# Splitting the edge-destination one-hot table by degree column block and moving it, with its source, to other SBUF addresses

A Trainium2 kernel in raw Bass, reviewed for correctness before it was run.

## The reference

~~~python
import numpy as np
import jax
import jax.numpy as jnp
def _softmax(x, axis=-1):
    return jax.nn.softmax(x, axis=axis)
def _gelu(x):
    return jax.nn.gelu(x, approximate=True)
def _silu(x):
    return jax.nn.silu(x)
def _sigmoid(x):
    return jax.nn.sigmoid(x)
def _layernorm(x, axis=-1, eps=1e-05):
    m = jnp.mean(x, axis=axis, keepdims=True)
    v = jnp.var(x, axis=axis, keepdims=True)
    return (x - m) / jnp.sqrt(v + eps)
def _scatter_add(tgt, idx, src, axis=0):
    return tgt.at[idx].add(src)
def _segment_sum(src, seg, n):
    return jax.ops.segment_sum(src, seg, n)
kernel_name = 'mk_gnn_preln_d2_gnn_r8_20d13c'
def setup_inputs(seed: int=0):
    np.random.seed(seed)
    _w = jnp.asarray
    def _rec_inputs():
        import jax
        import jax.numpy as jnp
        _gk = jax.random.key(seed)
        x = -6.985e-05 + 0.9998 * jax.random.normal(jax.random.fold_in(_gk, 1), (1250, 512), jnp.float32)
        src = jax.random.randint(jax.random.fold_in(_gk, 2), (20000,), 0, 1250, jnp.int32)
        dst = jax.random.randint(jax.random.fold_in(_gk, 3), (20000,), 0, 1250, jnp.int32)
        _o = jnp.argsort(dst, stable=True)
        src = src[_o]
        dst = dst[_o]
        return (x, src, dst)
    x, src, dst = _rec_inputs()
    def _L0_gnn_setup():
        import jax, jax.numpy as jnp
        import numpy as np
        B = 32
        MAXN = 256
        HEADS = 8
        DH = 64
        M = 256
        D = 512
        EPS = 1e-05
        KEPS = 1e-06
        def _batchnorm(x, g, b):
            mu = jnp.mean(x, axis=0)
            var = jnp.mean((x - mu) ** 2, axis=0)
            return (x - mu) * jax.lax.rsqrt(var + EPS) * g + b
        def _forward(x, batch, edge_index, norm1_g, norm1_b, norm2_g, norm2_b, W_conv, b_conv, Wq, Wk, Wv, Wo, proj):
            N = x.shape[0]
            E = edge_index.shape[1]
            h = x
            xn = _batchnorm(x, norm1_g, norm1_b)
            msg = xn[edge_index[0]]
            agg = jax.ops.segment_sum(msg, edge_index[1], num_segments=N)
            deg = jax.ops.segment_sum(jnp.ones((E,), x.dtype), edge_index[1], num_segments=N)
            agg = agg / jnp.maximum(deg, 1.0)[:, None]
            conv_out = jax.nn.relu(agg @ W_conv + b_conv)
            counts = jax.ops.segment_sum(jnp.ones((N,), jnp.int32), batch, num_segments=B)
            offsets = jnp.concatenate([jnp.zeros((1,), jnp.int32), jnp.cumsum(counts)[:-1]])
            pos = jnp.arange(N, dtype=jnp.int32) - offsets[batch]
            h_dense = jnp.zeros((B, MAXN, D), x.dtype).at[batch, pos].set(h)
            mask = jnp.zeros((B, MAXN), bool).at[batch, pos].set(True)
            def heads(t, W):
                return (t @ W).reshape(B, MAXN, HEADS, DH).transpose(0, 2, 1, 3)
            q, k, v = (heads(h_dense, Wq), heads(h_dense, Wk), heads(h_dense, Wv))
            scale = DH ** (-0.25)
            def phi(t, is_query):
                t = t * scale
                u = jnp.einsum('bhnd,md->bhnm', t, proj)
                diag = 0.5 * jnp.sum(t * t, axis=-1, keepdims=True)
                if is_query:
                    m_ = jnp.max(u, axis=-1, keepdims=True)
                else:
                    m_ = jnp.max(u, axis=(-2, -1), keepdims=True)
                return jnp.exp(u - diag - jax.lax.stop_gradient(m_)) / np.sqrt(M) + KEPS
            qf = phi(q, True)
            kf = phi(k, False) * mask[:, None, :, None]
            vm = v * mask[:, None, :, None]
            kv = jnp.einsum('bhnm,bhnd->bhmd', kf, vm)
            z = 1.0 / (jnp.einsum('bhnm,bhm->bhn', qf, kf.sum(axis=2)) + KEPS)
            attn = jnp.einsum('bhnm,bhmd->bhnd', qf, kv) * z[..., None]
            attn = attn.transpose(0, 2, 1, 3).reshape(B, MAXN, D) @ Wo
            h_attn = attn[batch, pos]
            return _batchnorm(conv_out + h_attn + h, norm2_g, norm2_b)
        key = jax.random.key(seed)
        ks = jax.random.split(key, 10)
        sizes = 1024 + np.arange(B) * 131 % 1025
        N = int(sizes.sum())
        E = N * 8
        batch = jnp.asarray(np.repeat(np.arange(B), sizes), dtype=jnp.int32)
        edge_index = jax.random.randint(ks[0], (2, E), 0, N, dtype=jnp.int32)
        s = 1.0 / np.sqrt(D)
        return {'x': jax.random.normal(ks[1], (N, D), jnp.float32), 'batch': batch, 'edge_index': edge_index, 'norm1_g': jnp.ones((D,), jnp.float32), 'norm1_b': jnp.zeros((D,), jnp.float32), 'norm2_g': jnp.ones((D,), jnp.float32), 'norm2_b': jnp.zeros((D,), jnp.float32), 'W_conv': jax.random.normal(ks[2], (D, D), jnp.float32) * s, 'b_conv': jnp.zeros((D,), jnp.float32), 'Wq': jax.random.normal(ks[3], (D, D), jnp.float32) * s, 'Wk': jax.random.normal(ks[4], (D, D), jnp.float32) * s, 'Wv': jax.random.normal(ks[5], (D, D), jnp.float32) * s, 'Wo': jax.random.normal(ks[6], (D, D), jnp.float32) * s, 'proj': jax.random.normal(ks[7], (M, DH), jnp.float32)}
    _L0_gnn_all = _L0_gnn_setup()
    _L0_gnn_in = {k: v for k, v in _L0_gnn_all.items() if k in ('norm1_g', 'norm1_b', 'norm2_g', 'norm2_b', 'W_conv', 'b_conv', 'Wq', 'Wk', 'Wv', 'Wo', 'proj')}
    del _L0_gnn_all
    def _L1_gnn_setup():
        import jax, jax.numpy as jnp
        import numpy as np
        BN_EPS = 1e-05
        def batch_norm(h, gamma, beta):
            mu = jnp.mean(h, axis=0)
            var = jnp.var(h, axis=0)
            return (h - mu) * jax.lax.rsqrt(var + BN_EPS) * gamma + beta
        key = jax.random.key(seed)
        ks = jax.random.split(key, 6)
        N, E, dim = (6250, 200000, 512)
        hidden = dim * 2
        x = jax.random.normal(ks[0], (N, dim), dtype=jnp.float32)
        edge_index = jax.random.randint(ks[1], (2, E), 0, N, dtype=jnp.int64)
        s1 = 1.0 / np.sqrt(dim)
        s2 = 1.0 / np.sqrt(hidden)
        return {'x': x, 'edge_index': edge_index, 'eps': jnp.float32(0.0), 'W1': jax.random.uniform(ks[2], (dim, hidden), jnp.float32, -s1, s1), 'b1': jnp.zeros((hidden,), jnp.float32), 'g1': jnp.ones((hidden,), jnp.float32), 'be1': jnp.zeros((hidden,), jnp.float32), 'W2': jax.random.uniform(ks[3], (hidden, dim), jnp.float32, -s2, s2), 'b2': jnp.zeros((dim,), jnp.float32), 'g2': jnp.ones((dim,), jnp.float32), 'be2': jnp.zeros((dim,), jnp.float32)}
    _L1_gnn_all = _L1_gnn_setup()
    _L1_gnn_in = {k: v for k, v in _L1_gnn_all.items() if k in ('eps', 'W1', 'b1', 'g1', 'be1', 'W2', 'b2', 'g2', 'be2')}
    del _L1_gnn_all
    return {'x': x, 'src': src, 'dst': dst, 'L0_gnn_norm1_g': _L0_gnn_in['norm1_g'], 'L0_gnn_norm1_b': _L0_gnn_in['norm1_b'], 'L0_gnn_norm2_g': _L0_gnn_in['norm2_g'], 'L0_gnn_norm2_b': _L0_gnn_in['norm2_b'], 'L0_gnn_W_conv': _L0_gnn_in['W_conv'], 'L0_gnn_b_conv': _L0_gnn_in['b_conv'], 'L0_gnn_Wq': _L0_gnn_in['Wq'], 'L0_gnn_Wk': _L0_gnn_in['Wk'], 'L0_gnn_Wv': _L0_gnn_in['Wv'], 'L0_gnn_Wo': _L0_gnn_in['Wo'], 'L0_gnn_proj': _L0_gnn_in['proj'], 'L1_gnn_eps': _L1_gnn_in['eps'], 'L1_gnn_W1': _L1_gnn_in['W1'], 'L1_gnn_b1': _L1_gnn_in['b1'], 'L1_gnn_g1': _L1_gnn_in['g1'], 'L1_gnn_be1': _L1_gnn_in['be1'], 'L1_gnn_W2': _L1_gnn_in['W2'], 'L1_gnn_b2': _L1_gnn_in['b2'], 'L1_gnn_g2': _L1_gnn_in['g2'], 'L1_gnn_be2': _L1_gnn_in['be2']}
def reference(x, src, dst, L0_gnn_norm1_g, L0_gnn_norm1_b, L0_gnn_norm2_g, L0_gnn_norm2_b, L0_gnn_W_conv, L0_gnn_b_conv, L0_gnn_Wq, L0_gnn_Wk, L0_gnn_Wv, L0_gnn_Wo, L0_gnn_proj, L1_gnn_eps, L1_gnn_W1, L1_gnn_b1, L1_gnn_g1, L1_gnn_be1, L1_gnn_W2, L1_gnn_b2, L1_gnn_g2, L1_gnn_be2):
    import jax
    import jax.numpy as jnp
    def _L0_gnn_ref(x, batch, edge_index, norm1_g, norm1_b, norm2_g, norm2_b, W_conv, b_conv, Wq, Wk, Wv, Wo, proj):
        import jax, jax.numpy as jnp
        import numpy as np
        B = 32
        MAXN = 256
        HEADS = 8
        DH = 64
        M = 256
        D = 512
        EPS = 1e-05
        KEPS = 1e-06
        def _batchnorm(x, g, b):
            mu = jnp.mean(x, axis=0)
            var = jnp.mean((x - mu) ** 2, axis=0)
            return (x - mu) * jax.lax.rsqrt(var + EPS) * g + b
        def _forward(x, batch, edge_index, norm1_g, norm1_b, norm2_g, norm2_b, W_conv, b_conv, Wq, Wk, Wv, Wo, proj):
            N = x.shape[0]
            E = edge_index.shape[1]
            h = x
            xn = _batchnorm(x, norm1_g, norm1_b)
            msg = xn[edge_index[0]]
            agg = jax.ops.segment_sum(msg, edge_index[1], num_segments=N)
            deg = jax.ops.segment_sum(jnp.ones((E,), x.dtype), edge_index[1], num_segments=N)
            agg = agg / jnp.maximum(deg, 1.0)[:, None]
            conv_out = jax.nn.relu(agg @ W_conv + b_conv)
            counts = jax.ops.segment_sum(jnp.ones((N,), jnp.int32), batch, num_segments=B)
            offsets = jnp.concatenate([jnp.zeros((1,), jnp.int32), jnp.cumsum(counts)[:-1]])
            pos = jnp.arange(N, dtype=jnp.int32) - offsets[batch]
            h_dense = jnp.zeros((B, MAXN, D), x.dtype).at[batch, pos].set(h)
            mask = jnp.zeros((B, MAXN), bool).at[batch, pos].set(True)
            def heads(t, W):
                return (t @ W).reshape(B, MAXN, HEADS, DH).transpose(0, 2, 1, 3)
            q, k, v = (heads(h_dense, Wq), heads(h_dense, Wk), heads(h_dense, Wv))
            scale = DH ** (-0.25)
            def phi(t, is_query):
                t = t * scale
                u = jnp.einsum('bhnd,md->bhnm', t, proj)
                diag = 0.5 * jnp.sum(t * t, axis=-1, keepdims=True)
                if is_query:
                    m_ = jnp.max(u, axis=-1, keepdims=True)
                else:
                    m_ = jnp.max(u, axis=(-2, -1), keepdims=True)
                return jnp.exp(u - diag - jax.lax.stop_gradient(m_)) / np.sqrt(M) + KEPS
            qf = phi(q, True)
            kf = phi(k, False) * mask[:, None, :, None]
            vm = v * mask[:, None, :, None]
            kv = jnp.einsum('bhnm,bhnd->bhmd', kf, vm)
            z = 1.0 / (jnp.einsum('bhnm,bhm->bhn', qf, kf.sum(axis=2)) + KEPS)
            attn = jnp.einsum('bhnm,bhmd->bhnd', qf, kv) * z[..., None]
            attn = attn.transpose(0, 2, 1, 3).reshape(B, MAXN, D) @ Wo
            h_attn = attn[batch, pos]
            return _batchnorm(conv_out + h_attn + h, norm2_g, norm2_b)
        return _forward(x, batch, edge_index, norm1_g, norm1_b, norm2_g, norm2_b, W_conv, b_conv, Wq, Wk, Wv, Wo, proj)
    def _L1_gnn_ref(x, edge_index, eps, W1, b1, g1, be1, W2, b2, g2, be2):
        import jax, jax.numpy as jnp
        import numpy as np
        BN_EPS = 1e-05
        def batch_norm(h, gamma, beta):
            mu = jnp.mean(h, axis=0)
            var = jnp.var(h, axis=0)
            return (h - mu) * jax.lax.rsqrt(var + BN_EPS) * gamma + beta
        N = x.shape[0]
        src, dst = (edge_index[0], edge_index[1])
        agg = jax.ops.segment_sum(x[src], dst, num_segments=N)
        h = (1.0 + eps) * x + agg
        h = jax.nn.relu(batch_norm(h @ W1 + b1, g1, be1))
        h = h @ W2 + b2
        h = jax.nn.relu(batch_norm(h, g2, be2))
        return x + h
    edge_index = jnp.stack([src, dst])
    batch0 = jnp.zeros((1250,), jnp.int32)
    h = jnp.maximum(_layernorm(x, axis=-1), 0.0)
    x = x + _L0_gnn_ref(h, batch0, edge_index, L0_gnn_norm1_g, L0_gnn_norm1_b, L0_gnn_norm2_g, L0_gnn_norm2_b, L0_gnn_W_conv, L0_gnn_b_conv, L0_gnn_Wq, L0_gnn_Wk, L0_gnn_Wv, L0_gnn_Wo, L0_gnn_proj)
    h = jnp.maximum(_layernorm(x, axis=-1), 0.0)
    x = x + _L1_gnn_ref(h, edge_index, L1_gnn_eps, L1_gnn_W1, L1_gnn_b1, L1_gnn_g1, L1_gnn_be1, L1_gnn_W2, L1_gnn_b2, L1_gnn_g2, L1_gnn_be2)
    return x
_drawn_inputs = setup_inputs
def setup_inputs(seed=0):
    import zlib
    import numpy as np
    out = dict(_drawn_inputs(seed))
    spreads = {'L0_gnn_norm1_g': (1.0, 0.2),
     'L0_gnn_norm1_b': (0.0, 0.1),
     'L0_gnn_norm2_g': (1.0, 0.2),
     'L0_gnn_norm2_b': (0.0, 0.1),
     'L0_gnn_b_conv': (0.0, 0.1),
     'L1_gnn_b1': (0.0, 2.0),
     'L1_gnn_g1': (1.0, 0.2),
     'L1_gnn_be1': (0.0, 0.394),
     'L1_gnn_b2': (0.0, 2.0),
     'L1_gnn_g2': (1.0, 0.2),
     'L1_gnn_be2': (0.0, 0.307)}
    factors = {'L0_gnn_Wq': 29.768,
     'L0_gnn_Wk': 3.614,
     'L0_gnn_Wv': 29.464,
     'L0_gnn_Wo': 29.856,
     'L0_gnn_proj': 32.568}
    for name, (base, spread) in spreads.items():
        noise = np.random.default_rng([zlib.crc32(name.encode()), seed]).standard_normal(out[name].shape)
        drawn = base * np.exp(spread * noise) if base else spread * noise
        out[name] = jnp.asarray(drawn.astype(out[name].dtype))
    for name, factor in factors.items():
        out[name] = (out[name] * factor).astype(out[name].dtype)
    return out
~~~

## The kernel before

This version passed the check below.

Parts that the change does not touch are left out, as marked.

~~~python
from contextlib import ExitStack
import concourse.bass as bass
from concourse import mybir
F32 = mybir.dt.float32
F32R = mybir.dt.float32r
F16 = mybir.dt.float16
F8 = mybir.dt.float8e4
I32 = mybir.dt.int32
U8 = mybir.dt.uint8
ALU = mybir.AluOpType
ACT = mybir.ActivationFunctionType
AX = mybir.AxisListType
P = 128
KIB = 1024
N, D, HID, E = 1250, 512, 1024, 20000
HEADS, DH, M, MAXN = 8, 64, 256, 256
LN_EPS = BN_EPS = 1e-5
KEPS = 1e-6
T = 10
L = N // T
FB = D // P
HB = HID // P
EROW = E // L
GRAN = 32
GPR = EROW // GRAN
REACH = 8
WIDE = (GPR - 1 + REACH) * GRAN
W = 50
NW = N // W
LANE = 10
LANES = N // LANE
LPW = W // LANE
CPL = T * LANE
CODES = LPW * CPL
CHUNKS = REACH * GRAN // P
JOBS = LPW * CHUNKS
FAR = 2
PAD_DST = 2000
TILE_BASE = 1500
COLS = [(0, 450), (450, 400), (850, 400)]
NC = len(COLS)
Y_TILES = [(0, 1), (1, 2), (2, 4), (4, 6), (6, 8), (8, 10)]
Y_PIECES = [(a * L, b * L) for a, b in Y_TILES]
Y_OF = [next(j for j, (a, b) in enumerate(Y_TILES) if a <= i < b) for i in range(T)]
TILE_SHIFT, TILE_MUL = 17, 1049
assert all(d * TILE_MUL >> TILE_SHIFT == d // L for d in range(N))
assert L * T == N and W * NW == N and LANE * LANES == N and CODES <= 512 and EROW * L == E and GPR * GRAN == EROW
assert JOBS * CPL == FAR * CODES and PAD_DST >= N + LANE and LANES == L
PARAMS = [("n1g", FB), ("n1b", FB), ("n2g", FB), ("n2b", FB), ("bc", FB),
          ("b1", HB), ("g1", HB), ("be1", HB), ("b2", FB), ("g2", FB), ("be2", FB)]
NPAR = sum(n for _, n in PARAMS)
# ... lines 52 to 54 left out
SLOTS = [s.split() for s in (
# ... lines 56 to 59 left out
SQ_AT, SPLIT_AT, H_AT, EDGES_OF_AT = 4, 7, 7, 10
SPARE = {"start": 18, "chosen": 7, "hT0": 3, "hT1": 2, "hT2": 3}
ROWS_AFTER = {0: (4,), 1: (5, 6), 2: (7,), 3: (8, 9)}
LONE_FROM = 8
COUNT_BANK = [t % 2 if t < LONE_FROM else 0 for t in range(NW)]
COUNT_PREV = [max((u for u in range(t) if COUNT_BANK[u] == COUNT_BANK[t]), default=None) for t in range(NW)]
LAST_IN_1 = max(t for t in range(NW) if COUNT_BANK[t])
assert len(SLOTS) == NW + 1
LAST = "A31 F2 D2 A02 A12 A22 A32 A33".split()
LAST_COLS = {"A32": (850, 300), "A33": (1150, 100)}
def unit_cols(name):
    return LAST_COLS.get(name, COLS[min(int(name[2]), NC - 1)])
A1_FIRST = [(f, c) for f in (0, 1) for c in range(NC)]
A1_REST = [(f, c) for c in range(NC) for f in (2, 3)]
FIRST_TILES = 2
PAIR_BANKS = {f"UK{g}": (2, 3) for g in range(4)} | {f"{u}{g}": (4, 5) for g in range(4) for u in ("UQ", "QT")}
LONE_BANKS = {name: bank for bank, names in enumerate((
# ... lines 77 to 80 left out
LAST_BANKS = (6, 4, 0, 1, 2, 3, 7, 5)
assert len(LAST_BANKS) == len(LAST)
def plan_banks():
# ... lines 84 to 90 left out
    for slot in SLOTS:
        for name in slot:
# ... lines 93 to 95 left out
            elif name in LONE_BANKS:
                take(name, LONE_BANKS[name])
    for name, bank in zip(LAST, LAST_BANKS):
        take(name, bank)
    for n, (f, c) in enumerate(A1_FIRST):
        take(f"B{f}{c}", n)
    take("x0", 6)
    take("x1", 7)
    for i in range(T):
        if i >= 2:
            take(f"x{i}", 6)
        take(f"g{i}", 7)
    for n, (f, c) in enumerate(A1_REST):
        take(f"B{f}{c}", n)
    n = 6
# ... lines 111 to 115 left out
    for f in range(FB):
# ... lines 117 to 119 left out
        for j in range(len(OUT_TILES) if f < FB - 1 else 0):
            take(f"out{f}{j}", 6 + (3 * f + j) % 2)
    for j, bank in enumerate(END_BANKS):
        take(f"out{FB - 1}{j}", bank)
    return place
SQ1_AT, HIGH1_AT = (20, 21), (23, 24)
RAW = [name for slot in SLOTS for name in slot if name[0] == "A"]
OUT_TILES = [(0, 4), (4, 8), (8, 10)]
END_TILES = [(0, 2), (2, 4), (4, 6), (6, 8), (8, 10)]
END_ORDER, END_BANKS, END_DVE = (1, 0, 3, 2, 4), (7, 0, 1, 2, 6), (1, 3)
# ... lines 130 to 133 left out
PLACE = plan_banks()
# ... lines 135 to 145 left out
def gnn_kernel(nc, x, src, dst, params, eps, w_conv, wq, wk, wv, wo, proj, w1, w2, out):
    with ExitStack() as ctx:
        sems = {}
        def sem(name):
            if name not in sems:
                sems[name] = ctx.enter_context(nc.semaphore(name))
            return sems[name]
        def place(name, shape, dt, kib):
            pad = nc.sbuf_tensor(name + "_at", [P, int(kib * KIB)], U8)
            pad.__enter__()
            it = nc.sbuf_tensor(name, shape, dt)
# ... lines 157 to 159 left out
            return t
        iota_code = place("iota_code", [P, CODES], F16, 0.25)
        lane_from = place("lane_from", [P, LANES], F16, 1.25)
        lane_base = place("lane_base", [1, CHUNKS * LANES], F16, 1.5)
        src_base = place("src_base", [1, CHUNKS * LANES], F16, 2)
        tile_len = place("tile_len", [1, P], F16, 2.5)
        ones16 = place("ones16", [P, P], F16, 3.25)
        zeros16 = place("zeros16", [P, 1], F16, 3.5)
        ident = place("ident", [P, P], F32, 4.5)
# ... lines 169 to 184 left out
        irregular = place("irregular", [1, 1], I32, 6.90625)
        neg_bc = place("neg_bc", [P, FB], F32, 6.9375)
        falls = place("falls", [L, 1], F16, 7)
        keys = place("keys", [L, GPR + 1], F16, 7.03125)
        n_falls = place("n_falls", [1, 1], F32, 7.0625)
        longest = place("longest", [1, 2], F32, 7.09375)
        st_row = place("st_row", [L, 2, 6], F32, 7.46875)
        att255 = place("att255", [P, FB], F32, 7.5625)
        st_f = place("st_f", [P, HB, NC + 1, 6], F32, 85.5)
        mv_f = place("mv_f", [P, HB, 2], F32, 86.84375)
        mv_row = place("mv_row", [L, T, 2], F32, 86.90625)
        bn_tmp = place("bn_tmp", [P, 2, HB], F32, 87)
        bn_s = place("bn_s", [P, HB], F32, 87.09375)
        bn_t = place("bn_t", [P, HB], F32, 87.125)
        ln_tmp = place("ln_tmp", [L, 2, T], F32, 87.15625)
        var_eps = place("var_eps", [P, HB], F32, 7.65625)
        ln_s = place("ln_s", [L, T], F32, 87.25)
        ln_b = place("ln_b", [L, T], F32, 87.3125)
        kmax1 = place("kmax1", [P, HEADS], F32, 87.4375)
        kmaxall = place("kmaxall", [P, HEADS], F32, 87.46875)
        nbk = place("nbk", [P, HEADS, 2], F32, 87.5)
        nbq = place("nbq", [P, HEADS, 2], F32, 87.5625)
        qmax = place("qmax", [P, HEADS, 2], F32, 87.625)
        zden = place("zden", [P, 2, 4], F32, 87.6875)
        diag = place("diag", [P, 2, HEADS, 2], F32, 87.75)
        AT = place("AT", [L, T, N], F16, 8)
        ATlo_all = place("ATlo", [L, T * N], F8, 32.5)
        ATlo = ATlo_all[:].rearrange("p (t n) -> p t n", t=T)
        hh = place("hh", [L, T, D], F16, 45)
        hl = place("hl", [L, T, D], F16, 55)
        hT = place("hT", [P, FB, N], F32, 65)
        ring = place("ring", [P, 2, JOBS, CPL], F16, 112.75)
        S = place("S", [P, 2, JOBS, P], F16, 116.75)
        edge = place("edge", [L, 2, WIDE], I32, 121.75)
        lane2 = place("lane2", [P, LANES * CHUNKS, 2], F16, 124.75)
        code2 = place("code2", [P, LANES * CHUNKS, 2], F16, 205.75)
        dst2 = place("dst2", [P, LANES * CHUNKS, 2], F16, 130.5)
        edges_of = place("edges_of", [P, CHUNKS, N], F16, 32.5)
        below = place("below", [L, GPR + 1, LANES], F16, 125.75)
        first = place("first", [L, GPR, P], F16, 127.25)
        src_tile = place("src_tile", [P, CHUNKS * LANES], I32, 129)
        tile16 = place("tile16", [P, CHUNKS * LANES], F16, 130)
        edge16 = place("edge16", [L, 2, WIDE], F16, 88)
        fall = place("fall", [L, EROW], F16, 89.5)
        from_row = place("from_row", [1, LANES + 1], F32, 90)
        span_row = place("span_row", [1, LANES], F32, 90.5)
        dg = place("dg", [P, 2, MAXN], F32, 134.5)
        tqk = place("tqk", [P, 2, FB, MAXN], F32, 138)
        sq = place("sq", [P, 2, FB, MAXN], F32, 146)
        wA = place("wA", [P, FB, D], F32, 154)
        wB = place("wB", [P, FB, D], F32, 162)
        vaug = place("vaug", [P, 2, HEADS, DH + 1], F32, 170)
        attn = place("attn", [P, 2, D], F32, 174.25)
        attnT = place("attnT", [P, FB, MAXN], F32, 178.25)
        HR = T
        hring = place("hring", [L, HR, D], F32, 182.25)
        x_in = [place(f"x_in{n}", [L, 2, D], F32, at) for n, at in enumerate((45, 49, 53, 57, 61))]
        def x_tile(i):
            return x_in[i // 2][:, i % 2, :]
        kf = place("kf", [P, 4, 2, M], F32, 182.25)
        qf = place("qf", [P, 2, 2, M], F32, 190.25)
        qfT = place("qfT", [P, 2, 2, MAXN], F32, 194.25)
        kv = place("kv", [P, HEADS, 2, DH + 1], F32, 198.25)
        projT = place("projT", [P, M], F32, 203.25)
        proj_d = place("proj_d", [P, 2, P], F32, 204.25)
        par_r = place("par_r", [NPAR, P], F32, 205.25)
        agg_hi = place("agg_hi", [P, FB, N], F16, 88)
        agg_lo = place("agg_lo", [P, FB, N], F16, 97.78125)
        hn = place("hn", [P, 2, FB, L], F32, 88)
        wC = place("wC", [P, FB, D], F32, 92)
        hn_hi = place("hn_hi", [P, 2, FB, L], F16, 132.5)
        hn_lo = place("hn_lo", [P, 2, FB, L], F16, 134.46875)
        wC_hi = place("wC_hi", [P, FB, D], F16, 100)
        wC_lo = place("wC_lo", [P, FB, D], F16, 104)
        raw = place("raw", [P, 2, COLS[0][1]], F32, 100)
        st_1 = place("st_1", [P, FB, T, 6], F32, 108)
        tmpr = place("tmpr", [P, 2, COLS[0][1]], F32, 109.1875)
        aggf = place("aggf", [P, 4, COLS[0][1]], F32, 130.75)
        rdb = place("rdb", [P, N], F32, 146)
        x1 = place("x1", [L, T, D], F32, 154)
        w1_s = [place(f"w1_s{half}", [P, 2, HID], F32, at) for half, at in enumerate((92, 162))]
        w1_hi = place("w1_hi", [P, FB, HID], F16, 138)
        w1_lo = place("w1_lo", [P, FB, HID], F16, 182.25)
        sq1 = place("sq1", [P, 2, HID], F32, 138)
        w2_s = [place(f"w2_s{half}", [P, HB // 2, D], F32, at) for half, at in enumerate((112.75, 120.75))]
        w2_hi = place("w2_hi", [P, HB, D], F16, 198.25)
        w2_lo = place("w2_lo", [P, HB, D], F16, 190.25)
        sq2 = place("sq2", [P, HB // 2, D], F32, 198.25)
        ssq_w, mean_w, scale_w, undo_w = ([place(f"{kind}_w{layer}", [P, 2], F32, 85 + 0.0625 * k + 0.015625 * layer)
                                          for layer in range(2)]
                                         for k, kind in enumerate(("ssq", "mean", "scale", "undo")))
        agg_terms = place("agg_terms", [P, 4], F32, 85.25)
        hring1 = place("hring1", [L, 3, D], F32, 146)
# ... lines 278 to 283 left out
        banks = [ctx.enter_context(nc.psum_tensor(f"bank{i}", [P, 512], F32)) for i in range(8)]
# ... lines 285 to 315 left out
        EDGE_LOADS = ((0, 112, WIDE), (112, L - 114, WIDE), (L - 2, 1, 2 * EROW), (L - 1, 1, EROW))
        def w_t(w):
            return w.rearrange("(k p) n -> p k n", p=P)
        ROWS = (slice(0, 112), slice(112, L))
# ... lines 320 to 333 left out
        NCONST = 10
        block = ctx.enter_context(nc.Block())
        @block.sync
        def _(sp):
# ... lines 338 to 347 left out
            for a in range(2):
                sp.dma_start(proj_d[:, :, a * DH:(a + 1) * DH], proj.rearrange("(a p) d -> p a d", p=P))\
                  .then_inc(sem("d_par"), 16)
            sp.dma_start(eps_col[:], eps.broadcast_to([P, 1])).then_inc(sem("d_par"), 16)
            load_x(sp, 3)
            load_x(sp, 4)
# ... lines 354 to 372 left out
            for f in range(FB):
                for n, j in enumerate(out_order(f)):
                    sp.wait_ge(sem("s_out"), 3 * f + n + 1)
                    for r in ROWS if f < FB - 1 else ROWS[:1]:
# ... lines 377 to 379 left out
        def _(pool):
            own = Own(pool, sem("own_pool"))
            pool.memset(ones16[:], 1.0).then_inc(sem("s_ones"), 1)
            pool.iota(lane_from[:], [[LANE, LANES]], base=0, channel_multiplier=0,
                      allow_small_or_imprecise_dtypes=True).then_inc(sem("s_from"), 1)
            pool.iota(lane_base[:], [[-LANE, LANES], [0, CHUNKS]], base=-TILE_BASE // T, channel_multiplier=0,
                      allow_small_or_imprecise_dtypes=True).then_inc(sem("s_base"), 1)
            pool.memset(src_base[:], float(TILE_BASE)).then_inc(sem("s_base"), 1)
# ... lines 388 to 392 left out
            pool.iota(granule[:], [[1, GPR]], base=0, channel_multiplier=GPR,
                      allow_small_or_imprecise_dtypes=True).then_inc(c, 1)
            pool.iota(iota_code[:], [[1, CODES]], base=0, channel_multiplier=0,
                      allow_small_or_imprecise_dtypes=True).then_inc(c, 1)
            pool.memset(minus_half[:], -0.5).then_inc(c, 1)
# ... lines 398 to 493 left out
        def _(act):
# ... lines 495 to 511 left out
            SCALE = float(DH) ** -0.25
# ... lines 513 to 707 left out
            def high_agg1(order):
                nonlocal n
                for f, ci in order:
                    c0, w = COLS[ci]
                    act.wait_ge(sem("s_agf1"), n + 1)
                    copy(agg_hi[:, f, c0:c0 + w], aggf[:, n % 4, 0:w]).then_inc(sem("s_agh1"), 1)
# ... lines 714 to 716 left out
            def z_out(b, ci):
                c0, w = COLS[ci]
                if ci == 0 and b >= 2:
                    act.wait_ge(sem("s_al"), b - 1)
# ... lines 721 to 726 left out
            def z_norm(b):
                act.wait_ge(sem("s_bnz"), b + 1)
                for c0, w in [(0, N)] if b < HB - 1 else COLS:
                    z = zr[:, b % 2, c0:c0 + w]
                    act.activation(z, z, ACT.Relu, bias=bn_t[:, b:b + 1], scale=bn_s[:, b:b + 1])\
# ... lines 732 to 739 left out
            def u_out(f, ci):
                c0, w = COLS[ci]
                ps = read_group(act, f"U{f}{ci}")
                if f == FB - 1:
# ... lines 744 to 747 left out
            def u_norm(f):
# ... lines 749 to 751 left out
                if f == FB - 1:
                    for ci in range(NC):
                        bank, turn = PLACE[f"U{f}{ci}"]
                        act.wait_ge(free[bank], turn + 1)
                for j, (t0, t1) in enumerate(out_tiles(f)):
                    if f == FB - 1 and j in END_DVE:
                        continue
# ... lines 759 to 767 left out
            u_norm(FB - 1)
            for n, j in enumerate(END_ORDER):
                act.wait_ge(sem("s_out"), 3 * (FB - 1) + n + 1)
                store(act, FB - 1, j, ROWS[1])
        @block.vector
        def _(dve):
            own = Own(dve, sem("own_dve"))
            dve.memset(edge[96:L, :, EROW:], PAD_DST).then_inc(sem("s_pad"), 1)
            dve.wait_ge(sem("d_dst"), 16 * len(EDGE_LOADS))
            own.step(dve.tensor_copy(keys[:], edge[:, 0, 0:EROW + GRAN:GRAN]))
            own.step(dve.memset(keys[0:1, 0:1], -1.0))
            dve.wait_ge(sem("s_from"), 1)
            own.step(dve.tensor_tensor(below[:], lane_from[0:L].unsqueeze(1).broadcast_to([L, GPR + 1, LANES]),
                                       keys[:].unsqueeze(2).broadcast_to([L, GPR + 1, LANES]), ALU.is_gt))
            dve.tensor_tensor(first[:, :, 0:LANES], below[:, 0:GPR, :], below[:, 1:, :], ALU.subtract)\
               .then_inc(sem("s_first"), 1)
            def row_terms(i):
                dve.tensor_scalar(ln_tmp[:, 0, i:i + 1], mv_row[:, i, 1:2], LN_EPS, None, ALU.add)
                return dve.tensor_scalar(ln_tmp[:, 1, i:i + 1], mv_row[:, i, 0:1], -1.0, None, ALU.mult)
            def row_stats(i):
                x_landed(dve, i)
                own.step(dve.bn_stats(st_row[:, i % 2, :], x_tile(i)))
                own.step(dve.bn_aggr(mv_row[:, i, :], st_row[:, i % 2, :]))
                row_terms(i).then_inc(sem("s_mv"), 1)
            for i in range(3):
                row_stats(i)
            own.step(dve.tensor_tensor(fall[:], edge[:, 0, 0:EROW], edge[:, 0, 1:EROW + 1], ALU.is_gt))
            dve.tensor_reduce(falls[:], fall[:], AX.X, ALU.max).then_inc(sem("s_falls"), 1)
            def twice(a):
                return a.unsqueeze(2).broadcast_to([P, CHUNKS * LANES, 2])
            ps = read_group(dve, "chosen1")[:, 0:CHUNKS * LANES]
            own.step(dve.tensor_scalar(tile16[:], ps, float(L // 2), 1.0 / L, ALU.subtract, ALU.mult))
            free_group(dve.scalar_tensor_tensor(lane2[:], twice(tile16[:]), float(-L), twice(ps), ALU.mult, ALU.add), "chosen1")
            ps = read_group(dve, "chosen0")[:, 0:CHUNKS * LANES]
            own.step(dve.scalar_tensor_tensor(code2[:], twice(ps), float(T), twice(tile16[:]), ALU.mult, ALU.add))
            dve.wait_ge(free[PLACE["chosen1"][0]], PLACE["chosen1"][1] + 1)
            def local_destinations():
                free_group(dve.tensor_scalar(dst2[:], twice(ps), float(TILE_BASE // T), None, ALU.add), "chosen0")
            def edges_of_destinations():
                dve.wait_ge(free[PLACE["chosen0"][0]], PLACE["chosen0"][1] + 1)
                shape = [P, LANES, LANE // 2, 2]
                for c in range(CHUNKS):
                    dve.tensor_tensor(edges_of[:, c, :].rearrange("p (h q d) -> p h q d", h=LANES, d=2),
                                      pairs(iota_code[:, 0:LANE]).unsqueeze(1).broadcast_to(shape),
                                      dst2[:].rearrange("p (h c) d -> p c h d", c=CHUNKS)[:, c].unsqueeze(2).broadcast_to(shape),
                                      ALU.is_equal).then_inc(sem("s_edges_of"), 1)
            def irregular_flag():
                ps = read_group(dve, "firsts")
                own.mark(dve.memset(from_row[:, LANES:], float(EROW * L // GRAN - 1)))
                own.mark(dve.tensor_copy(from_row[:, 0:LANES], ps[0:1, 0:LANES]))
                own.step(dve.tensor_copy(n_falls[:], ps[0:1, P:P + 1]))
                dve.sem_inc(free[PLACE["firsts"][0]], 1)
                own.step(dve.tensor_tensor(span_row[:], from_row[:, 1:], from_row[:, 0:LANES], ALU.subtract))
                own.step(dve.tensor_reduce(longest[:, 0:1], span_row[:], AX.X, ALU.max))
                own.step(dve.tensor_scalar(longest[:, 1:2], longest[:, 0:1], float(REACH - 1), None, ALU.is_gt))
                own.step(dve.tensor_tensor(irregular[:], longest[:, 1:2], n_falls[:], ALU.add))
                dve.sem_inc(sem("s_flag"), 1)
            def pairs(a):
                return a.rearrange("p (q d) -> p q d", d=2)
            def one_hots(t):
                if t >= 2:
                    dve.wait_ge(sem("s_win"), t - 1)
                jobs = slice(t * JOBS, (t + 1) * JOBS)
                for o, n, values in ((S, P, lane2), (ring, CPL, code2)):
                    shape = [P, JOBS, n // 2, 2]
                    ins = dve.tensor_tensor(o[:, t % 2].rearrange("p j (q d) -> p j q d", d=2),
                                            pairs(iota_code[:, 0:n]).unsqueeze(1).broadcast_to(shape),
                                            values[:, jobs, :].unsqueeze(2).broadcast_to(shape), ALU.is_equal)
                ins.then_inc(sem("s_hot"), 1)
            n_raw = [0]
            def attention(name):
                if name == "P":
                    ps = read_group(dve, name)
                    free_group(dve.tensor_copy(diag[:], ps[:, 0:32].rearrange("p (a n h) -> p a h n", a=2, n=2)), name)
                    dve.wait_ge(free[PLACE[name][0]], PLACE[name][1] + 1)
                elif name[:2] == "UK":
                    for j, h in enumerate(heads_of(name)):
                        ps = read_group(dve, f"{name}.{j}")
                        own.mark(dve.tensor_reduce(kmax1[:, h:h + 1], ps[:], AX.X, ALU.max))
                    own.after(own.n)
                    dve.sem_inc(sem("s_kmax"), 1)
                elif name[:2] == "MX":
# ... lines 850 to 854 left out
                    dve.scalar_tensor_tensor(nbk[:, 2 * g:2 * g + 2, :], diag[:, 1, 2 * g:2 * g + 2, :], -1.0,
                                             kmaxall[:, 2 * g:2 * g + 2].unsqueeze(2).broadcast_to([P, 2, 2]),
                                             ALU.mult, ALU.subtract).then_inc(sem("s_nbk"), 1)
                elif name[:2] == "UQ":
                    for j, h in enumerate(heads_of(name)):
                        ps = read_group(dve, f"{name}.{j}")
                        own.step(dve.tensor_reduce(qmax[:, h, :], ps[:].rearrange("p (n m) -> p n m", n=2), AX.X, ALU.max))
                        dve.scalar_tensor_tensor(nbq[:, h, :], diag[:, 0, h, :], -1.0, qmax[:, h, :],
                                                 ALU.mult, ALU.subtract).then_inc(sem("s_nbq"), 1)
                elif name[0] == "O":
# ... lines 865 to 869 left out
                    for h in range(2):
                        o = attn[:, :, (2 * g + h) * DH:(2 * g + h + 1) * DH]
                        zz = zden[:, 1, 2 * h:2 * h + 2].unsqueeze(2).broadcast_to([P, 2, DH])
                        ins = dve.tensor_tensor(o, ps[:, h, :, 0:DH], zz, ALU.mult)
                    free_group(ins, name)
                elif name[0] == "D":
                    c0, w = COLS[int(name[1])]
                    dve.wait_ge(sem("s_bn1"), 1)
                    d = rdb[:, c0:c0 + w]
# ... lines 879 to 899 left out
            def weight_low(layer, half):
                dve.wait_ge(sem(f"s_w{layer + 1}h"), half + 1)
                lo, hi, raw_w = ((w1_lo, w1_hi, w1_s), (w2_lo, w2_hi, w2_s))[layer]
                k = raw_w[half].shape[1]
                ks = slice(k * half, k * half + k)
                dve.scalar_tensor_tensor(lo[:, ks, :], raw_w[half][:], scale_w[layer][:, 0:1], hi[:, ks, :],
# ... lines 906 to 952 left out
            def further_edges(t):
                with dve.If_lt(none_r, flag_r):
# ... lines 955 to 961 left out
                    with dve.Fori(0, EROW // FAR) as i:
                        dve.wait_ge(sem("s_grp"), dve.snap(made, min_val=1, max_val=1 << 20))
                        for j in range(FAR):
                            dve.tensor_scalar(S[0:L, t % 2, j, :], iota_code[0:L, 0:P], far_src[:, bass.ds(i + j * (EROW // FAR), 1)],
                                              None, ALU.is_equal)
                            ins = dve.tensor_scalar(far_ring[:, j, :], iota_code[0:L], far_code[:, bass.ds(i + j * (EROW // FAR), 1)],
                                                    float(-CODES * t), ALU.subtract, ALU.is_equal)
                        ins.then_inc(sem("s_hotx"), 1)
                        dve.reg_add(made, made, 1)
# ... lines 971 to 1164 left out
            for f in range(FB):
                for ci in range(NC):
                    c0, w = COLS[ci]
                    bank, turn = PLACE[f"U{f}{ci}"]
                    if f < FB - 1:
# ... lines 1170 to 1200 left out
        def _(pe):
            def mm(o, l, r, start, stop):
                return pe.matmul(o, l, r, start=start, stop=stop, skip_group_check=True)
            def keep_busy(n, ps):
                for _ in range(n):
                    mm(ps[:, 0:COLS[0][1]], ones16[:], ones16[:, 0:1].broadcast_to([P, COLS[0][1]]), True, True)
            pe.wait_ge(sem("s_ones"), 1)
            keep_busy(SPARE["start"], banks[0])
            lanes_of = [open_group(pe, f"chosen{a}")[:, 0:CHUNKS * LANES] for a in range(2)]
            pe.wait_ge(sem("s_base"), 3)
            mm(lanes_of[0], ones16[0:1, :], lane_base[:], True, False)
            mm(lanes_of[1], tile_len[:], src_base[:], True, False)
            pe.wait_ge(sem("s_edge16"), 2)
            pe.wait_ge(sem("s_first"), 1)
            for a in (1, 0):
                for c in range(CHUNKS):
                    o = lanes_of[a].rearrange("p (h c) -> p c h", c=CHUNKS)[:, c, :]
                    for g in range(GPR):
                        e0 = g * GRAN + c * P
                        ins = mm(o, edge16[:, a, e0:e0 + P], first[:, g, 0:LANES], False, c == CHUNKS - 1 and g == GPR - 1)
                close_group(ins, f"chosen{a}")
            keep_busy(SPARE["chosen"], banks[0])
            pe.wait_ge(sem("s_const"), NCONST)
            def first_granules():
                pe.wait_ge(sem("s_falls"), 1)
                ps = open_group(pe, "firsts")
                for g in range(GPR):
                    mm(ps[0:1, 0:LANES], granule[0:L, g:g + 1], first[:, g, 0:LANES], g == 0, g == GPR - 1)
                close_group(mm(ps[0:1, P:P + 1], falls[:], ones16[0:L, 0:1], True, True), "firsts")
            def turn_rows(i, rows, slots, h_done, name):
                pe.wait_ge(sem(h_done), i + 1)
# ... lines 1232 to 1243 left out
            def aggregate(kind, blocks, ci):
                c0, w = unit_cols(f"{kind}{blocks[0]}{ci}")
                groups = []
                for f in blocks:
                    ps, fs = open_group(pe, f"{kind}{f}{ci}"), slice(f * P, (f + 1) * P)
                    groups.append((ps[:, 0:w],
                                   [(h[:, k, fs], AT[:, k, c0:c0 + w]) for k in range(T) for h in (hh, hl)],
                                   [(h[:, k, fs], ATlo[:, k, c0:c0 + w]) for k in range(T) for h in (hh, hl)]))
                for f, ins in zip(blocks, accumulate(groups)):
                    close_group(ins, f"{kind}{f}{ci}")
            hT_ready = [False]
# ... lines 1255 to 1260 left out
            def attention(name):
                if name == "FR":
                    pe.wait_ge(sem("s_ssq"), 1)
                    close_group(mm(open_group(pe, name)[:, 0:1], ssq[:].broadcast_to([P, P]), ones32[:], True, True), name)
                    return
                if name in ("F1", "F2"):
# ... lines 1267 to 1269 left out
                    for half in range(2):
                        ins = mm(ps, ssq_w[layer][:, half:half + 1].broadcast_to([P, P]), ones32[:], half == 0, half == 1)
                    close_group(ins, name)
                    return
# ... lines 1274 to 1302 left out
                    return
                if name[:2] == "hT":
                    turn_rows(int(name[2]), hring, HR, "s_h", name)
                    return
                if name[0] in "VQK" and name[:2] not in ("KV", "QT") and not hT_ready[0]:
                    for i in range(3):
                        released(f"hT{i}")
                    hT_ready[0] = True
                if name == "PT":
                    pe.wait_ge(sem("d_par"), 64)
                    ps = open_group(pe, name)
                    for a in range(2):
                        pe.transpose(ps[:, a * P:(a + 1) * P], proj_d[:, a, :], ident[:])
                    ins = pe.transpose(ps[:, M:M + NPAR], par_r[:], ident[0:NPAR, 0:NPAR])
                elif name[0] == "V":
                    nt = int(name[1])
                    pe.wait_ge(sem("d_wB"), 32)
                    ps = open_group(pe, name)
                    for k in range(FB):
                        ins = mm(ps[:], hT[:, k, nt * P:(nt + 1) * P], wB[:, k, :], k == 0, k == FB - 1)
                elif name in ("Q0", "Q1", "K0", "K1"):
                    w, d, n = (wA, "d_wA", 16) if name[0] == "Q" else (wB, "d_wB", 16)
                    pe.wait_ge(sem(d), n)
                    ps = open_group(pe, name)
                    for j in range(2):
                        f = 2 * int(name[1]) + j
                        for k in range(FB):
                            ins = mm(ps[:, j * MAXN:(j + 1) * MAXN], w[:, k, f * P:(f + 1) * P], hT[:, k, 0:MAXN],
                                     k == 0, k == FB - 1)
                elif name[0] == "D":
                    c0, w = COLS[int(name[1])]
                    windows = -(-(c0 + w) // W)
                    pe.wait_ge(sem("s_at"), windows)
                    low_done(windows)
                    if name == "D0":
                        released("P")
                    pe.wait_ge(sem("s_edges_of"), CHUNKS)
                    ps = open_group(pe, name)
                    with pe.If_lt(none_r, flag_r):
                        for a in (AT, ATlo):
                            for k in range(T):
                                ins = mm(ps[:, 0:w], ones16[0:L, :], a[:, k, c0:c0 + w], a is AT and k == 0, a is ATlo and k == T - 1)
                        close_group(ins, name)
                    with pe.Else():
                        for c in range(CHUNKS):
                            ins = mm(ps[:, 0:w], ones16[:], edges_of[:, c, c0:c0 + w], c == 0, c == CHUNKS - 1)
                        close_group(ins, name)
                    pe.end_ifs()
                    return
                elif name[0] == "N":
                    a = int(name[1])
                    for half in range(2):
                        released(f"{'QK'[a]}{half}")
                    ps = open_group(pe, name)
                    for f in range(FB):
                        rows = slice(f * P // FB, (f + 1) * P // FB)
                        ins = mm(ps[rows, 0:MAXN], head_sel[:], sq[:, a, f, :], True, True)
                elif name == "P":
                    released("N0")
                    released("N1")
                    ps = open_group(pe, name)
                    for a in range(2):
                        for n in range(2):
                            c = 16 * a + 8 * n
                            ins = mm(ps[:, c:c + HEADS], dg[:, a, n * P:(n + 1) * P],
                                     ident[:].rearrange("p (f r) -> p f r", f=FB)[:, :, 0:2], True, True)
                elif name[:2] in ("UQ", "UK"):
                    a, g = "QK".index(name[1]), int(name[2])
                    released(f"{name[1]}{g // 2}")
                    pair = [open_group(pe, f"{name}.{j}") for j in range(2)]
                    for n in range(2):
                        for j in range(2):
                            rows = slice(j * DH, (j + 1) * DH)
                            ins = mm(pair[j][:, n * M:(n + 1) * M], tqk[rows, a, g, n * P:(n + 1) * P],
                                     projT[rows, :], True, True)
                            if n == 1:
                                close_group(ins, f"{name}.{j}")
                    return
                elif name[:2] == "MX":
                    g = int(name[2])
                    pe.wait_ge(sem("s_kmax"), g + 1)
                    ps = open_group(pe, name)
                    for j, h in enumerate(heads_of(name)):
                        ins = mm(ps[:, j * P:(j + 1) * P], kmax1[:, h:h + 1].broadcast_to([P, P]), ident[:], True, True)
                elif name[:2] == "KV":
                    g = int(name[2])
# ... lines 1389 to 1436 left out
            def accumulate(groups):
                for ps, pairs, _ in groups:
                    mm(ps, *pairs[0], True, False)
                with pe.If_lt(none_r, flag_r):
                    for ps, _, extra in groups:
# ... lines 1442 to 1444 left out
                last = []
                for ps, pairs, _ in groups:
                    for n, (l, r) in enumerate(pairs[1:]):
                        ins = mm(ps, l, r, False, n == len(pairs) - 2)
                    last.append(ins)
                return last
# ... lines 1451 to 1454 left out
            def count(ps, t, j, start, stop):
                k = j // CHUNKS
                return mm(ps[:, k * CPL:(k + 1) * CPL], S[:, t % 2, j, :], ring[:, t % 2, j, :], start, stop)
            for t in range(NW):
# ... lines 1459 to 1472 left out
                for j in range(JOBS - 1):
                    count(ps, t, j, j % CHUNKS == 0, j % CHUNKS == CHUNKS - 1)
                with pe.If_lt(none_r, flag_r):
                    count(ps, t, JOBS - 1, False, True).then_inc(sem("s_grp"), 1)
                    mm(ps[:, 0:CODES], zeros16[0:L, 0:1].broadcast_to([L, P]), iota_code[0:L, :], True, False)
                    far_ring = ring[0:L, t % 2].rearrange("p (j k) n -> p j (k n)", j=FAR)
                    with pe.Fori(0, EROW // FAR):
# ... lines 1480 to 1483 left out
                        ins.then_inc(sem("s_grp"), 1)
                    mm(ps[:, 0:1], ones16[0:L, :], zeros16[0:L, 0:1], False, True).then_inc(sem("s_win"), 1)
                with pe.Else():
                    pe.sem_inc(sem("s_grp"), 1)
# ... lines 1488 to 1491 left out
            def agg1_rows(k):
# ... lines 1493 to 1496 left out
                for f, ci in A1_FIRST:
                    c0, w = COLS[ci]
                    name = f"B{f}{ci}"
                    ps = open_group(pe, name) if k == 0 else banks[PLACE[name][0]]
# ... lines 1501 to 1505 left out
            def agg1_extra():
                pe.wait_ge(sem("s_hlb"), T)
                with pe.If_lt(none_r, flag_r):
                    for f, ci in A1_FIRST:
                        c0, w = COLS[ci]
                        fs = slice(f * P, (f + 1) * P)
                        for k in range(T):
# ... lines 1513 to 1599 left out
def kernel(**inputs):
# ... lines 1601 to 1617 left out
    args = {k: nc.dram_tensor(k, a.shape, _mybir.dt.from_np(a.dtype), kind="ExternalInput").ap()
            for k, a in arrays.items()}
    o = nc.dram_tensor("out", (N, D), _mybir.dt.float32, kind="ExternalOutput").ap()
# ... lines 1621 to 1624 left out
~~~

## The change

The degree sums D0, D1 and D2 multiply ones by a one-hot table of edge destinations. That table was one tensor laid over `ATlo`. The change gives each of the three column blocks in `COLS` its own tensor, placed over scratch that is dead by then, so the table no longer shares bytes with `ATlo`. Each degree unit now waits for the blocks up to its own, through a rising threshold on `s_edges_of`, and `dst2` moves up half a KiB.

~~~diff
--- before.py
+++ after.py
@@ -217,10 +217,10 @@
         S = place("S", [P, 2, JOBS, P], F16, 116.75)
         edge = place("edge", [L, 2, WIDE], I32, 121.75)
         lane2 = place("lane2", [P, LANES * CHUNKS, 2], F16, 124.75)
         code2 = place("code2", [P, LANES * CHUNKS, 2], F16, 205.75)
-        dst2 = place("dst2", [P, LANES * CHUNKS, 2], F16, 130.5)
-        edges_of = place("edges_of", [P, CHUNKS, N], F16, 32.5)
+        dst2 = place("dst2", [P, LANES * CHUNKS, 2], F16, 131)
+        edges_of = [place(f"edges_of{c}", [P, CHUNKS, w], F16, at) for c, ((_, w), at) in enumerate(zip(COLS, (125.75, 127.53125, 151)))]
         below = place("below", [L, GPR + 1, LANES], F16, 125.75)
         first = place("first", [L, GPR, P], F16, 127.25)
         src_tile = place("src_tile", [P, CHUNKS * LANES], I32, 129)
         tile16 = place("tile16", [P, CHUNKS * LANES], F16, 130)
@@ -804,14 +804,17 @@
             def local_destinations():
                 free_group(dve.tensor_scalar(dst2[:], twice(ps), float(TILE_BASE // T), None, ALU.add), "chosen0")
             def edges_of_destinations():
                 dve.wait_ge(free[PLACE["chosen0"][0]], PLACE["chosen0"][1] + 1)
-                shape = [P, LANES, LANE // 2, 2]
-                for c in range(CHUNKS):
-                    dve.tensor_tensor(edges_of[:, c, :].rearrange("p (h q d) -> p h q d", h=LANES, d=2),
-                                      pairs(iota_code[:, 0:LANE]).unsqueeze(1).broadcast_to(shape),
-                                      dst2[:].rearrange("p (h c) d -> p c h d", c=CHUNKS)[:, c].unsqueeze(2).broadcast_to(shape),
-                                      ALU.is_equal).then_inc(sem("s_edges_of"), 1)
+                for (c0, w), ones in zip(COLS, edges_of):
+                    h0, h1 = c0 // LANE, (c0 + w) // LANE
+                    shape = [P, h1 - h0, LANE // 2, 2]
+                    for c in range(CHUNKS):
+                        dve.tensor_tensor(ones[:, c, :].rearrange("p (h q d) -> p h q d", q=LANE // 2, d=2),
+                                          pairs(iota_code[:, 0:LANE]).unsqueeze(1).broadcast_to(shape),
+                                          dst2[:].rearrange("p (h c) d -> p c h d", c=CHUNKS)[:, c, h0:h1]
+                                          .unsqueeze(2).broadcast_to(shape),
+                                          ALU.is_equal).then_inc(sem("s_edges_of"), 1)
             def irregular_flag():
                 ps = read_group(dve, "firsts")
                 own.mark(dve.memset(from_row[:, LANES:], float(EROW * L // GRAN - 1)))
                 own.mark(dve.tensor_copy(from_row[:, 0:LANES], ps[0:1, 0:LANES]))
@@ -1335,18 +1338,18 @@
                     pe.wait_ge(sem("s_at"), windows)
                     low_done(windows)
                     if name == "D0":
                         released("P")
-                    pe.wait_ge(sem("s_edges_of"), CHUNKS)
+                    pe.wait_ge(sem("s_edges_of"), CHUNKS * (int(name[1]) + 1))
                     ps = open_group(pe, name)
                     with pe.If_lt(none_r, flag_r):
                         for a in (AT, ATlo):
                             for k in range(T):
                                 ins = mm(ps[:, 0:w], ones16[0:L, :], a[:, k, c0:c0 + w], a is AT and k == 0, a is ATlo and k == T - 1)
                         close_group(ins, name)
                     with pe.Else():
                         for c in range(CHUNKS):
-                            ins = mm(ps[:, 0:w], ones16[:], edges_of[:, c, c0:c0 + w], c == 0, c == CHUNKS - 1)
+                            ins = mm(ps[:, 0:w], ones16[:], edges_of[int(name[1])][:, c, :], c == 0, c == CHUNKS - 1)
                         close_group(ins, name)
                     pe.end_ifs()
                     return
                 elif name[0] == "N":
~~~

## The check

The check is the build for the chip, then a run in the instruction-level simulator with its race detector on. The run must end, and the outputs must be finite and agree with the reference within bounds. The ways it can end:

A. it passes
B. a data race: two accesses to the same memory (SBUF, PSUM or DRAM) that nothing orders, a PSUM bank conflict among them
C. a semaphore race: a wait that different increments can meet, or an increment or clear that is not ordered with a wait and can change what the wait sees
D. deadlock or hang: instructions wait on each other for ever, whether the build finds the cycle, the simulator stops, or the run times out
E. NaN or inf turns up in an output or on the way
F. wrong values: finite, but they differ from the reference by more than the check allows
G. a read of memory that was never written or still holds another tile's data, or an access out of bounds
H. the build refuses the kernel: no space, an operand or instruction that the hardware rules do not allow, or a check of the builder such as low-precision accumulation
I. the chip stops the program with an error

## The review, before the run

**Sizes.** CHUNKS = 8·32/128 = 2.
- Block 0 is 2·450·2 = 1800 B at 125.75 KiB and ends at 127.508.
- Block 1 is 1600 B at 127.53125 and ends at 129.094.
- Block 2 is 1600 B at 151 and ends at 152.5625.
- `dst2` is 1000 B at 131 and ends at 131.977.

The blocks do not overlap each other, `lane2` (ends 125.727), `tile16` (130 to 130.488) or `dst2`.

**Blocks 0 and 1 over `below` and `first`.** `below` (125.75 to 127.215) is last read by the DVE subtract that makes `first`. `first` (127.25 to 128.5) is read by PE in the "chosen" groups and in `first_granules`. DVE's `irregular_flag` does `read_group(dve, "firsts")`. The flag it produces is needed by the `If_lt(none_r, flag_r)` of the first window. DVE has therefore waited behind PE's last read of `first` long before `EDGES_OF_AT` = 10. Safe.

**Block 1 over `src_tile`.** It covers 96 bytes, 129 to 129.094. The visible code takes the tile number from `tile16` straight out of PSUM, and nothing shown reads `src_tile`. Any use would have to be in left-out code, most plausibly the irregular path. The drawn edges do not take that path: dst is sorted, so there are no falls. A lane holds about 160 edges, or 5 granules, against a limit of 7.

**Block 2 over `sq`.** `sq` spans 146 to 154, so the block lies in `sq[:, 1]`, the squares of K, read by PE in N1. P calls `released("N1")`, and DVE reads P before writing `diag`. DVE's write at window 10 is ordered if P's slot comes before it. The slot table is left out. P feeds `nbk`, `nbq` and later attention units, and it precedes D0, so an early slot is very likely.

**Block 2 against later tenants.** `rdb` ends at 146 + 4.883 = 150.883, below 151. `sq1` and `w1_hi` end at 146. `hring1` (146 to 152) belongs to layer 1, after the batch norm that depends on every A unit and on D2's `rdb`. Safe.

**Blocks 0 and 1 under `w2_s1`.** This is the place that deserves the least trust. `w2_s1` covers 120.75 to 128.75, over all of block 0 and most of block 1.
- Its load must already wait for DVE's last read of `lane2` in window 24. It must also wait for PE's last read of the tail of `S[:, 1]`, which is count 23, so `s_win` reaches at least 24.
- D1 needs only 17 windows. It serves A01, A11 and A21, which run before `LAST`, so it likely runs before count 23.
- The Trainium skill's TensorE page says matmuls complete in program order, so an `s_win` count after D1 covers D1's reads.
- D2 runs in `LAST`, beside the W2 load, and its block is the one placed at 151.
- The load's exact wait is not shown.

**`dst2`.** At 131 it meets only `aggf` (130.75 to 137.78), a layer-1 buffer that already overlapped the old address. Its read after write on DVE is still guarded by the wait on `free[PLACE["chosen0"][0]]`.

**Semaphore.** DVE makes 3·2 = 6 increments in block order. PE waits `CHUNKS * (int(name[1]) + 1)`, which is 2, 4, 6. One in-order producer means no wait can be met by another block's increments. DVE produces all six at window 10, independently of D0, so the higher thresholds add no cycle.

**Shapes.** The bounds are h0:h1 = 0:45, 45:85 and 85:125. Each `ones[:, c, :]` is w = 10·(h1−h0), split as h × 5 × 2. Both broadcast inputs match `[P, h1-h0, 5, 2]`, and innermost pairs stay contiguous. The matmul reads `[P, w]` into `ps[:, 0:w]` with the same w. Every element and all 128 partitions are written before use.

**Build and numerics.** All operands start at partition 0, addresses are 32-byte multiples, and tensor names are unique. The values are the same exact zeros and ones in f16, so the degree sums do not change.

Chances: A 0.82, B 0.10, C 0.01, D 0.01, E 0.01, F 0.02, G 0.01, H 0.02, I 0.00.

Forecast: A.

## The result

The version passed the check.

## An earlier try

An earlier version of this change read memory that it had not written, or went out of bounds:

~~~text
RuntimeError: Attempt to read data for sbuf tensor edges_of (id: 127) accessed memory that's potentially conflicting with
  - w2_s1 (line 157, 
~~~

From that version to this one:

~~~diff
--- before.py
+++ after.py
@@ -213,19 +213,19 @@
         hh = place("hh", [L, T, D], F16, 45)
         hl = place("hl", [L, T, D], F16, 55)
         hT = place("hT", [P, FB, N], F32, 65)
         ring = place("ring", [P, 2, JOBS, CPL], F16, 112.75)
         S = place("S", [P, 2, JOBS, P], F16, 116.75)
         edge = place("edge", [L, 2, WIDE], I32, 121.75)
         lane2 = place("lane2", [P, LANES * CHUNKS, 2], F16, 124.75)
         code2 = place("code2", [P, LANES * CHUNKS, 2], F16, 205.75)
         dst2 = place("dst2", [P, LANES * CHUNKS, 2], F16, 131)
-        edges_of = place("edges_of", [P, CHUNKS, N], F16, 125.75)
+        edges_of = [place(f"edges_of{c}", [P, CHUNKS, w], F16, at) for c, ((_, w), at) in enumerate(zip(COLS, (125.75, 127.53125, 151)))]
         below = place("below", [L, GPR + 1, LANES], F16, 125.75)
         first = place("first", [L, GPR, P], F16, 127.25)
         src_tile = place("src_tile", [P, CHUNKS * LANES], I32, 129)
         tile16 = place("tile16", [P, CHUNKS * LANES], F16, 130)
         edge16 = place("edge16", [L, 2, WIDE], F16, 88)
         fall = place("fall", [L, EROW], F16, 89.5)
         from_row = place("from_row", [1, LANES + 1], F32, 90)
         span_row = place("span_row", [1, LANES], F32, 90.5)
         dg = place("dg", [P, 2, MAXN], F32, 134.5)
@@ -799,24 +799,27 @@
             own.step(dve.tensor_scalar(tile16[:], ps, float(L // 2), 1.0 / L, ALU.subtract, ALU.mult))
             free_group(dve.scalar_tensor_tensor(lane2[:], twice(tile16[:]), float(-L), twice(ps), ALU.mult, ALU.add), "chosen1")
             ps = read_group(dve, "chosen0")[:, 0:CHUNKS * LANES]
             own.step(dve.scalar_tensor_tensor(code2[:], twice(ps), float(T), twice(tile16[:]), ALU.mult, ALU.add))
             dve.wait_ge(free[PLACE["chosen1"][0]], PLACE["chosen1"][1] + 1)
             def local_destinations():
                 free_group(dve.tensor_scalar(dst2[:], twice(ps), float(TILE_BASE // T), None, ALU.add), "chosen0")
             def edges_of_destinations():
                 dve.wait_ge(free[PLACE["chosen0"][0]], PLACE["chosen0"][1] + 1)
-                shape = [P, LANES, LANE // 2, 2]
-                for c in range(CHUNKS):
-                    dve.tensor_tensor(edges_of[:, c, :].rearrange("p (h q d) -> p h q d", h=LANES, d=2),
-                                      pairs(iota_code[:, 0:LANE]).unsqueeze(1).broadcast_to(shape),
-                                      dst2[:].rearrange("p (h c) d -> p c h d", c=CHUNKS)[:, c].unsqueeze(2).broadcast_to(shape),
-                                      ALU.is_equal).then_inc(sem("s_edges_of"), 1)
+                for (c0, w), ones in zip(COLS, edges_of):
+                    h0, h1 = c0 // LANE, (c0 + w) // LANE
+                    shape = [P, h1 - h0, LANE // 2, 2]
+                    for c in range(CHUNKS):
+                        dve.tensor_tensor(ones[:, c, :].rearrange("p (h q d) -> p h q d", q=LANE // 2, d=2),
+                                          pairs(iota_code[:, 0:LANE]).unsqueeze(1).broadcast_to(shape),
+                                          dst2[:].rearrange("p (h c) d -> p c h d", c=CHUNKS)[:, c, h0:h1]
+                                          .unsqueeze(2).broadcast_to(shape),
+                                          ALU.is_equal).then_inc(sem("s_edges_of"), 1)
             def irregular_flag():
                 ps = read_group(dve, "firsts")
                 own.mark(dve.memset(from_row[:, LANES:], float(EROW * L // GRAN - 1)))
                 own.mark(dve.tensor_copy(from_row[:, 0:LANES], ps[0:1, 0:LANES]))
                 own.step(dve.tensor_copy(n_falls[:], ps[0:1, P:P + 1]))
                 dve.sem_inc(free[PLACE["firsts"][0]], 1)
                 own.step(dve.tensor_tensor(span_row[:], from_row[:, 1:], from_row[:, 0:LANES], ALU.subtract))
                 own.step(dve.tensor_reduce(longest[:, 0:1], span_row[:], AX.X, ALU.max))
                 own.step(dve.tensor_scalar(longest[:, 1:2], longest[:, 0:1], float(REACH - 1), None, ALU.is_gt))
@@ -1330,28 +1333,28 @@
                             ins = mm(ps[:, j * MAXN:(j + 1) * MAXN], w[:, k, f * P:(f + 1) * P], hT[:, k, 0:MAXN],
                                      k == 0, k == FB - 1)
                 elif name[0] == "D":
                     c0, w = COLS[int(name[1])]
                     windows = -(-(c0 + w) // W)
                     pe.wait_ge(sem("s_at"), windows)
                     low_done(windows)
                     if name == "D0":
                         released("P")
-                    pe.wait_ge(sem("s_edges_of"), CHUNKS)
+                    pe.wait_ge(sem("s_edges_of"), CHUNKS * (int(name[1]) + 1))
                     ps = open_group(pe, name)
                     with pe.If_lt(none_r, flag_r):
                         for a in (AT, ATlo):
                             for k in range(T):
                                 ins = mm(ps[:, 0:w], ones16[0:L, :], a[:, k, c0:c0 + w], a is AT and k == 0, a is ATlo and k == T - 1)
                         close_group(ins, name)
                     with pe.Else():
                         for c in range(CHUNKS):
-                            ins = mm(ps[:, 0:w], ones16[:], edges_of[:, c, c0:c0 + w], c == 0, c == CHUNKS - 1)
+                            ins = mm(ps[:, 0:w], ones16[:], edges_of[int(name[1])][:, c, :], c == 0, c == CHUNKS - 1)
                         close_group(ins, name)
                     pe.end_ifs()
                     return
                 elif name[0] == "N":
                     a = int(name[1])
                     for half in range(2):
                         released(f"{'QK'[a]}{half}")
                     ps = open_group(pe, name)
                     for f in range(FB):
~~~

## Which parts matter

Each of these was run through the same check:

- the change without its part at lines 221 to 222 (from `dst2 = place("dst2", [P, LANES * CHUNKS, 2], F16, 130.5)`) of the kernel before: was refused by the build ("IndexError: too many indices for AP: access pattern is 2-dimensional, but 3 were indexed /   line 1624, in kernel: gnn_kernel(nc, out=o, **args) /   line 772, in gnn_kernel: @block.vector")
- the change without its part at lines 1339 to 1339 (from `pe.wait_ge(sem("s_edges_of"), CHUNKS)`) of the kernel before: passed the check

## Why

**The tail block and the W2 staging buffer.** This is where the change could fail, and an earlier try did. There `edges_of` was one tensor at 125.75 KiB. Its 5000 bytes ended at 130.633, and the run stopped on a read of it that was "potentially conflicting with" `w2_s1`.

`w2_s1` holds 4·512·4 bytes and covers 120.75 to 128.75. In the old row layout, columns 850 to 1249 of chunk 0 lay at 127.410 to 128.191, wholly inside it. The same columns of chunk 1 lay at 129.852 to 130.633, outside.

D2 reads those columns. Its wait is `pe.wait_ge(sem("s_at"), windows)` with windows = (850 + 400)/50 = 25, so it cannot start before all NW = 25 windows are in. By addresses, the W2 load needs the last reads of `lane2` (window 24) and of the tail of `S[:, 1]` (count 23). Nothing in those reuse conditions includes D2's read.

The passing version puts block 2 at 151, clear of `w2_s1`.

**Blocks 0 and 1, still under `w2_s1`.** Block 0 (125.75 to 127.508) and most of block 1 (127.531 to 129.094) still lie under it, and the check passes. Their readers wait for only 450/50 = 9 and 850/50 = 17 windows, so they can run before the last counts, though the slot table that places them is left out. This makes D2 the likely reader in the failed try, although the printed error does not name the reading instruction. If D1 were moved behind the last counts, the argument would no longer hold (not run).

**Block 2 among its neighbours.** It occupies 151 to 152.5625. `rdb` starts at 146 and has 5000 bytes, so it ends at 150.883. Had block 2 been placed at 146, the write of `rdb` for D0 could have landed on it before D2 read it (not run).

Block 2 also lies on `sq[:, 1]`, which N1 reads. P calls `released("N1")` before it starts, and DVE reads P into `diag`. DVE's write at `EDGES_OF_AT` = 10 is ordered behind N1's read if DVE reads P first. The slot table is left out; the run with the race detector raised nothing.

**Blocks 0 and 1 over `below` and `first`.** DVE has finished with `below` once `first` is made. PE's last read of `first` shown is in `first_granules`. DVE waits for that group in `irregular_flag` through `read_group(dve, "firsts")`.

**The semaphore.** DVE makes 3·2 = 6 increments in block order, and PE waits for 2, 4 and 6. The run with the flat wait for `CHUNKS` passed, so the check does not need the raised thresholds. D0's wait is 2 in both versions.

For D1 and D2, the waits for 17 and 25 windows probably give the order already. Windows from 12 on need one-hots that the same DVE stream makes after the table. The producer of `s_at` and the call site are left out, so this is a reading of the visible parts. The raised thresholds state the dependence directly.

**The layout line.** The run without lines 221 to 222 restored both the single tensor and the old `dst2`. The build refused it with "too many indices for AP", because the new loop expects a list of three-dimensional tensors and was given the single tensor. It shows that the list and the loop belong together and says nothing about addresses.

The move of `dst2` to 131 was needed when `edges_of` ended at 130.633. With blocks 0 and 1 ending by 129.094 and `tile16` at 130.488, the old 130.5 looks free as well (not run alone).

**Not settled.** The exact wait of the W2 load is not shown. Which branch of `If_lt(none_r, flag_r)` the passing run took is not printed either; in the code shown the `Else` branch is the one that reads the table, so the failed try's read points to that one.

## On a chip

A simulator pass is no chip run, and no chip run is shown. The Trainium skill's VectorE page says that a same-engine read after write without a semaphore can be stale on silicon. For `dst2` the code closes this with the wait on `free[PLACE["chosen0"][0]]`.

## The review in hindsight

The forecast was right, and the step that decided it was "D2 runs in `LAST`, beside the W2 load, and its block is the one placed at 151." The review named `w2_s1` as the place to trust least, and the earlier try failed on exactly that buffer.

Two things could have been sharper. It counted D1's 17 windows but not D2's: (850 + 400)/50 = 25. That number gives a reason for D2's block to leave `w2_s1`, without relying on the order in `LAST`.

It also set B at 0.10 and G at 0.01, while the tool reported this kind of overlap as a read of conflicting memory, which is class G.

On the semaphore its counts were correct. It did not notice that the raised thresholds are not needed for the check, as the run with the flat wait shows.

## What to carry to other kernels

When a table is moved over scratch that a later load reuses, work out for each slice the last reader and its place in its engine's program order, and check that the load's own wait covers that read. The windows a reader waits for tell how early it can run, not how late. Here the slices whose readers wait for 9 and 17 windows stayed under `w2_s1` and the check passed; the one whose reader waits for 25 was moved away, after a try that left part of it there had failed. Splitting a tensor by reader lets each piece be placed by its own lifetime. A run that passes with a weaker wait shows that the check raised nothing in that run; whether something else orders the accesses has to be read from the code.
